# A change to a kernel

A Trainium2 kernel in raw Bass. Each change is traced through the code before it is run; then its result is given, and at the end why.

## The inputs

From the reference program:

~~~python
kernel_name = 'mk_gnn_resnorm_d2_gnn_r8_b892a2'
~~~

The reference program's inputs, by name, type and shape:

~~~text
x: float32 [12500, 32]
src: int32 [200000]
dst: int32 [200000]
edge_attr_3: float32 [200000, 3]
edge_attr_32: float32 [200000, 32]
edge_attr_4: float32 [200000, 4]
edge_weight: float32 [200000]
L0_gnn_W1: float32 [32, 64]
L0_gnn_b1: float32 [64]
L0_gnn_W2: float32 [64, 256]
L0_gnn_b2: float32 [256]
L0_gnn_si_w0: float32 [8, 8]
L0_gnn_si_w1: float32 [8, 8]
L1_gnn_w1: float32 [1, 64]
L1_gnn_b1: float32 [64]
L1_gnn_w2: float32 [64, 384]
L1_gnn_b2: float32 [384]
~~~

## The kernel

This version passes the check below. Parts that the changes do not touch are left out, as marked.

~~~python
from contextlib import ExitStack
from math import pi, sqrt
import numpy as np
import concourse.bass as bass
from concourse import mybir
F32, BF16, I32 = mybir.dt.float32, mybir.dt.bfloat16, mybir.dt.int32
ALU = mybir.AluOpType
ACT = mybir.ActivationFunctionType
AX_X = mybir.AxisListType.X
P = 128
N_NODES, N_EDGES = 12500, 200000
MUL, FEAT = 8, 32
HID = 64
TILES = 16
CHUNK = TILES * P
RING = 2
CHUNKS = -(-N_EDGES // (CHUNK * RING)) * RING
ROUNDS = CHUNKS // RING
EDGES = CHUNKS * CHUNK
SETS = 4
SET = CHUNK // SETS
GROUP_TILES = 4
GROUPS = TILES // GROUP_TILES
N_GROUPS = CHUNKS * GROUPS
GROUP = GROUP_TILES * P
BLOCKS = -(-N_NODES // P)
PASSES_ALL = BLOCKS
FAR = float(4 * BLOCKS * P)
SELF_CHUNKS = -(-BLOCKS // 4)
LN_EPS = 1e-5
MM = MUL * MUL
W_PATHS, PATHS = (4, 7), (6, 7)
HALF_TILES = (4, 2)
HALVES = tuple(TILES // h for h in HALF_TILES)
PLAN = TILES + 2 * GROUPS
PE_TILES = ((0, 8), (0, 9))
PE_HALVES = tuple(-(-PE_TILES[n][1] // HALF_TILES[n]) for n in range(2))
DVE_SUMS = (((8, 12), (12, 16)), ((9, 12), (12, 16)))
GEO = (4, 9)
FRAME_PARTS = 4
PART_TILES = CHUNKS * TILES // FRAME_PARTS
# ... lines 42 to 51 left out
class Steps:
    def __init__(self, eng, sem, base=0):
        self.eng, self.sem, self.base, self.n = eng, sem, base, 0
    def done(self, instruction):
        instruction.then_inc(self.sem, 1)
        self.n += 1
        return self.n
    def need(self, n):
        self.eng.wait_ge(self.sem, self.base + n)
BODY_STEPS, PROLOGUE_STEPS, TAIL_STEPS = (9, 10), (6, 7), (10, 12)
def build(nc, x, x_nodes, x_self, src, dst, dst_rows, sh, feat, rel, dist, identity, w1_0, b1_0, w2_0, si, w1_1, b1_1,
          w2_1, out):
    x1 = nc.dram_tensor("x1_rows", [BLOCKS * P, FEAT], F32).ap()
    frame_dram = nc.dram_tensor("frames", [P, CHUNKS * TILES * GEO[1]], F32).ap()
    off_dram = nc.dram_tensor("window_offsets", [N_GROUPS], I32).ap()
    rem_dram = nc.dram_tensor("window_remainders", [N_GROUPS], F32).ap()
    with ExitStack() as ctx:
        def sb(name, shape, dt=F32):
            return ctx.enter_context(nc.sbuf_tensor(name, shape, dt))
        def psum(name, shape, dt=F32):
            return ctx.enter_context(nc.psum_tensor(name, shape, dt))
        def sem(name):
            return ctx.enter_context(nc.semaphore(name))
        def slots(make):
            return [make(z) for z in range(RING)]
        table = sb("table", [P, BLOCKS + 1, FEAT])
        plan0 = sb("plan0", [P, CHUNKS, PLAN])
        plan = sb("plan", [P, CHUNKS, PLAN])
# ... lines 80 to 109 left out
        rem_f = sb("rem_f", [P, 4])
        src_sb = slots(lambda z: sb(f"src{z}", [P, TILES], I32))
        geo_sb = slots(lambda z: sb(f"geo{z}", [P, TILES * max(GEO)]))
        mlp_sb = slots(lambda z: sb(f"mlp{z}", [P, CHUNK]))
        rows = slots(lambda z: sb(f"rows{z}", [P, TILES, FEAT]))
        hidden = sb("hidden", [P, RING, CHUNK])
        plan_sb = slots(lambda z: sb(f"slot_plan{z}", [P, PLAN]))
        gap = sb("gap", [P, TILES, P], BF16)
        onehot = slots(lambda z: sb(f"onehot{z}", [P, TILES, P], BF16))
        last_part = slots(lambda z: sb(f"last_part{z}", [P, TILES, FEAT], BF16))
        q_sb = slots(lambda z: sb(f"q{z}", [P, TILES * PATHS[1] * MUL]))
        split = slots(lambda z: sb(f"split{z}", [P, GROUPS, 2 * FEAT]))
        msg = slots(lambda z: sb(f"msg{z}", [P, TILES, FEAT]))
        rest = slots(lambda z: sb(f"rest{z}", [P, TILES, FEAT]))
        prod = sb("prod", [P, TILES * PATHS[1] * MM])
        sums = sb("sums", [P, TILES * PATHS[1] * MUL])
        t_a = sb("t_a", [P, TILES * 9 * MUL])
        t_b = sb("t_b", [P, TILES * 9 * MUL])
# ... lines 128 to 130 left out
        acc = slots(lambda z: psum(f"acc{z}", [P, 512]))
# ... lines 132 to 157 left out
        class LayerSemaphores:
            def __init__(self, n):
                self.per_chunk = []
                def ring(name, count=1):
                    made = slots(lambda z: sem(f"l{n}_{name}{z}"))
                    self.per_chunk += [(semaphore, count) for semaphore in made]
                    return made
                self.src_loaded = ring("src_loaded", 16)
# ... lines 166 to 178 left out
                self.sums_copied = ring("sums_copied")
                self.messages_ready = ring("messages_ready")
                self.rest_ready = ring("rest_ready")
                self.parts_ready = ring("parts_ready")
                self.onehot_ready = ring("onehot_ready")
                self.scattered = ring("scattered")
                self.windows_split = ring("windows_split")
                self.dve_body = sem(f"l{n}_dve_body")
                self.dve_prologue = sem(f"l{n}_dve_prologue")
                self.dve_tail = sem(f"l{n}_dve_tail")
                self.act_steps = sem(f"l{n}_act_steps")
        layers = [LayerSemaphores(0), LayerSemaphores(1)]
        def upper(ap):
            return ap.bitcast(BF16)[:, :, 1::2]
        def products(n):
            if n == 0:
                return prod[:, 0:TILES * 6 * MM].rearrange("p (i h t c) -> p i h t c", i=MUL, h=2, t=TILES)
            return prod[:].rearrange("p (i h t c) -> p i h t c", i=MUL, h=1, t=TILES)
        def sums_by_half(n):
            h = 2 - n
            return sums[:, 0:TILES * PATHS[n] * MUL].rearrange("p (h t c) -> p h t c", h=h, t=TILES)
        block = ctx.enter_context(nc.Block())
        def passes(eng):
            eng.wait_ge(windows_known, 1)
            return eng.value_load(passes_i[0:1, 0:1], min_val=1, max_val=PASSES_ALL)
        def round_of(eng, j, i):
            return eng.snap(j * ROUNDS + (i + 1))
        def next_chunk(z, r):
            return 1 - z, r + z
        @block.sync
        def _(sp):
# ... lines 210 to 221 left out
            for s in layers:
                for semaphore, count in s.per_chunk:
                    sp.sem_inc(semaphore, count)
            sp.dma_start(rel_sb[:], rel).then_inc(loaded["rel"], 16)
            def stream(n, count):
# ... lines 227 to 257 left out
        def _(pool):
            nc.gpsimd.iota(iota[:], pattern=[[1, P]], base=0, channel_multiplier=0,
                           allow_small_or_imprecise_dtypes=True)
            nc.gpsimd.iota(iota_p[:], pattern=[[0, 1]], base=0, channel_multiplier=1,
                           allow_small_or_imprecise_dtypes=True).then_inc(iota_ready, 1)
            pool.wait_ge(iota_ready, 1)
            nc.gpsimd.memset(hidden[HID:P, :, :], 0.0).then_inc(hidden_filled, 1)
# ... lines 265 to 270 left out
            def gather(n, z, r):
                s = layers[n]
                pool.wait_ge(s.rows_read[z], r)
                pool.wait_ge(s.rows_copied[z], r)
                pool.wait_ge(s.src_loaded[z], r * 16 + 16)
                pool.sem_inc(gather_turns, 1)
                table_rows = x if n == 0 else x1
                for t in range(TILES):
                    nc.gpsimd.indirect_dma_start(
                        out=rows[z][:, t, :], out_offset=None, in_=table_rows,
                        in_offset=bass.IndirectOffsetOnAxis(ap=src_sb[z][:, t:t + 1], axis=0),
                    ).then_inc(s.rows_gathered[z], 16)
            def reset_counts(n, r):
                s = layers[n]
                for z in range(RING):
                    pool.wait_ge(s.rows_read[z], r + 1)
                    pool.wait_ge(s.rows_copied[z], r + 1)
                pool.sem_inc(gather_turns, 1)
                pool.inc_swdge_sem(s.rows_gathered, [ROUNDS * 16 * TILES] * RING, mode="sub")
                pool.sem_inc(s.counts_reset, 1)
            def gather_all(n, count):
                with pool.Fori(0, count) as j:
                    with pool.Fori(0, ROUNDS) as i:
                        r = round_of(pool, j, i)
                        for z in range(RING):
                            gather(n, z, r)
                    reset_counts(n, round_of(pool, j, ROUNDS - 1))
# ... lines 298 to 304 left out
        def _(act):
            def spread_windows():
                act.wait_ge(windows_known, 1)
                act.dma_start(rem_dram.rearrange("(r c) -> r c", c=4), rem_f[0:N_GROUPS // 4, :]
                             ).then_inc(windows_stored, 16)
                act.dma_start(off_dram.rearrange("(r c) -> r c", c=4), off_i[0:N_GROUPS // 4, :]
                             ).then_inc(windows_stored, 16)
                act.wait_ge(windows_stored, 32)
                act.dma_start(rem_sb[:], rem_dram.unsqueeze(0).broadcast_to([P, N_GROUPS])).then_inc(loaded["rem"], 16)
                act.dma_start(offs0[:, GROUPS:], off_dram.unsqueeze(0)).then_inc(loaded["offs"], 16)
            def store_frames():
                act.wait_ge(lengths_squared, 1)
                lengths = work[:, 0:CHUNKS * TILES]
                nc.scalar.activation(lengths, lengths, ACT.Sqrt).then_inc(lengths_ready, 1)
                for part in range(FRAME_PARTS):
                    cols = PART_TILES * GEO[1]
                    act.wait_ge(frames_ready, part + 1)
                    act.dma_start(frame_dram[:, part * cols:(part + 1) * cols],
                                  prod[:, part % 2 * cols:part % 2 * cols + cols]).then_inc(frames_stored[part % 2], 16)
            def hide(n, z, r, half):
                s = layers[n]
                c0 = half * 2 * SET
                if half == 0:
                    act.wait_ge(s.weights_ready[z], r * HALVES[n])
                if n == 0:
                    act.wait_ge(s.hidden_summed[z], r * 2 + half + 1)
                    nc.scalar.activation(hidden[0:HID, z, c0:c0 + SET], hps[0:HID, :], ACT.Relu,
                                         bias=b1_sb[0:HID, 0:1])
                    nc.scalar.activation(hidden[0:HID, z, c0 + SET:c0 + 2 * SET], hps[HID:P, :], ACT.Relu,
                                         bias=b1_sb[HID:P, 0:1]).then_inc(s.hidden_ready[z], 1)
                else:
                    if half == 0:
                        act.wait_ge(s.mlp_loaded[z], r * 16 + 16)
                    nc.scalar.activation(hidden[0:HID, z, c0:c0 + 2 * SET], mlp_sb[z][0:HID, c0:c0 + 2 * SET],
                                         ACT.Relu, bias=b1_sb[0:HID, 1:2], scale=w1c_sb[:, 0:1]
                                         ).then_inc(s.hidden_ready[z], 1)
            def load_geo(n, k, z, r):
                s = layers[n]
                act.wait_ge(s.geo_used[z], r)
                if n == 0:
                    act.dma_start(geo_sb[z][:, 0:TILES * GEO[0]], sh[bass.ds(k, 1)].rearrange("k p c -> p (k c)")
                                  ).then_inc(s.geo_loaded[z], 16)
                else:
                    act.dma_start(geo_sb[z][:], frame_dram[:, bass.ds(k * (TILES * GEO[1]), TILES * GEO[1])]
                                  ).then_inc(s.geo_loaded[z], 16)
            def copy_rows(n, i, z, r):
                s = layers[n]
                act.wait_ge(s.weights_used[z], r * HALVES[n])
                act.wait_ge(s.rows_gathered[z], i * (16 * TILES) + 16 * TILES)
                s_ = rows[z][:, :, 0:MUL]
                if n == 0:
                    qa = q_sb[z][:, 0:TILES * 3 * MUL].rearrange("p (t a i) -> p t a i", t=TILES, a=3)
                    nc.scalar.activation(qa[:, :, 2, :], s_, ACT.Copy).then_inc(s.rows_copied[z], 1)
                else:
                    q = q_sb[z][:].rearrange("p (t a i) -> p t a i", t=TILES, i=MUL)
                    nc.scalar.activation(q[:, :, 0, :], s_, ACT.Copy)
                    nc.scalar.activation(q[:, :, 2, :], s_, ACT.Copy).then_inc(s.rows_copied[z], 1)
            def complete_q(z, r):
                s = layers[1]
                q = q_sb[z][:].rearrange("p (t a i) -> p t a i", t=TILES, i=MUL)
                act.wait_ge(s.rows_read[z], r + 1)
                nc.scalar.activation(q[:, :, 1, :], q[:, :, 3, :], ACT.Copy).then_inc(s.q_completed[z], 1)
            def copy_plan(n, k, z, r, steps):
                act.wait_ge(layers[n].windows_split[z], r)
                steps.done(nc.scalar.activation(plan_sb[z][:], plan[:, bass.ds(k, 1), :].rearrange("p k c -> p (k c)"),
                                                ACT.Copy))
            def distances(n, z, r, half, steps):
                s = layers[n]
                if half == 0:
                    steps.need(steps.n)
                    act.wait_ge(s.onehot_ready[1 - z], r + z)
                for t in range(half * TILES // 2, (half + 1) * TILES // 2):
                    ins = nc.scalar.activation(gap[:, t, :], iota[:], ACT.Abs, bias=plan_sb[z][:, t:t + 1])
                steps.done(ins)
            def one_hots(n, z, steps):
                s = layers[n]
                for half in range(2):
                    steps.need(steps.n - 1 + half)
                    t0, t1 = half * TILES // 2, (half + 1) * TILES // 2
                    ins = nc.scalar.activation(onehot[z][:, t0:t1, :], gap[:, t0:t1, :], ACT.Relu, scale=-1.0, bias=1.0)
                ins.then_inc(s.onehot_ready[z], 1)
            def copy_sums(n, z, r):
                s = layers[n]
                a, b = PE_TILES[n]
                cols = (b - a) * PATHS[n] * MUL
                act.wait_ge(s.products_summed[z], r + 1)
                nc.scalar.activation(sums_by_half(n)[:, :, a:b, :],
                                     red[:, 0:cols].rearrange("p (h t c) -> p h t c", h=2 - n, t=b - a), ACT.Copy
                                     ).then_inc(s.sums_copied[z], 1)
            def split_windows(n, z, r):
                s = layers[n]
                act.wait_ge(s.scattered[z], r + 1)
                for g in range(GROUPS):
                    for w in range(2):
                        ins = nc.scalar.activation(split[z][:, g, w * FEAT:(w + 1) * FEAT],
                                                   acc[z][:, g * FEAT:(g + 1) * FEAT], ACT.Identity,
                                                   scale=plan_sb[z][:, TILES + g * 2 + w:TILES + g * 2 + w + 1])
                ins.then_inc(s.windows_split[z], 1)
            def loop(n, count):
                s = layers[n]
                def body(i, z, r, last, steps):
                    k = i * RING + z
                    z1, r1 = next_chunk(z, r)
                    tail = last and z == RING - 1
                    if not tail:
                        copy_plan(n, k + 1, z1, r1, steps)
                        if n == 0:
                            copy_rows(n, i + z, z1, r1)
                        distances(n, z1, r1, 0, steps)
                    if not last:
                        load_geo(n, k + RING, z, r + 1)
                    if not tail:
                        distances(n, z1, r1, 1, steps)
                        if n == 0:
                            one_hots(n, z1, steps)
                    if not last:
                        hide(n, z, r + 1, 0)
                        if n == 1:
                            hide(n, z, r + 1, 1)
                    if n == 1:
                        if not tail:
                            one_hots(n, z1, steps)
                        if not last:
                            copy_rows(n, i + 1, z, r + 1)
                    if n == 0:
                        split_windows(n, z, r)
                        if not last:
                            hide(n, z, r + 1, 1)
                    if n == 1 and not last:
                        complete_q(z, r + 1)
                    if not tail:
                        copy_sums(n, z1, r1)
                    if n == 1:
                        split_windows(n, z, r)
                with act.Fori(0, count) as j:
                    r0 = round_of(act, j, 0)
                    steps = Steps(act, s.act_steps, (r0 - 1) * (RING * 3))
                    act.wait_ge(s.counts_reset, j + 1)
                    for z in range(RING):
                        load_geo(n, z, z, r0)
                    for z in range(RING):
                        for half in range(2):
                            hide(n, z, r0, half)
                    act.wait_ge(windows_moved, (0 if n == 0 else count + 1) + j + 1)
                    copy_plan(n, 0, 0, r0, steps)
                    copy_rows(n, 0, 0, r0)
                    if n == 1:
                        complete_q(0, r0)
                    for half in range(2):
                        distances(n, 0, r0, half, steps)
                    one_hots(n, 0, steps)
                    if n == 1:
                        copy_rows(n, 0, 1, r0)
                    copy_sums(n, 0, r0)
                    if n == 1:
                        complete_q(1, r0)
                    with act.Fori(0, ROUNDS - 1) as i:
# ... lines 462 to 469 left out
            def deviations(n):
                act.wait_ge(var_ready, n + 1)
                nc.scalar.activation(node_b[:], node_a[:], ACT.Sqrt, scale=1.0 / FEAT, bias=eps[:, 0:1]
                                     ).then_inc(std_ready, 1)
# ... lines 474 to 487 left out
        def _(pe):
            pe.wait_ge(loaded["self"], 32)
            for r in range(-(-SELF_CHUNKS // 4)):
                if r >= 4:
                    pe.wait_ge(self_added, r - 3)
                for c in range(4 * r, min(4 * r + 4, SELF_CHUNKS)):
                    col = (r % 4) * 512 + (c % 4) * P
                    ins = nc.tensor.matmul(wps[:, col:col + P], xs[:, c, :], si_sb[:], start=True, stop=True)
                ins.then_inc(self_ready, 1)
            def sum_hidden(n, z, r, half):
                s = layers[n]
                if half == 0:
                    pe.wait_ge(s.mlp_loaded[z], r * 16 + 16)
                    pe.wait_ge(s.hidden_ready[1 - z], (r + z) * 2)
                else:
                    pe.wait_ge(s.hidden_ready[z], r * 2 + 1)
                nc.tensor.matmul(hps[:], w1_sb[:, half, :], mlp_sb[z][:, 0:SET], start=True, stop=True
                                 ).then_inc(s.hidden_summed[z], 1)
            def weigh(n, z, r, halves, first=False):
                s = layers[n]
                H, T = HALVES[n], HALF_TILES[n]
                w2 = w2_sb[n][:].rearrange("p a c -> p (a c)")
                for q in halves:
                    if q == 0 or q == H // 2:
                        pe.wait_ge(s.hidden_ready[z], r * 2 + (1 if q == 0 else 2))
                    if q >= 2:
                        pe.wait_ge(s.weights_used[z], r * H + (q - 1))
                    elif first:
                        pe.wait_ge(s.weights_used[1 - z], r * H)
                    else:
                        pe.wait_ge(s.weights_used[1 - z], (r + z) * H + (q - 1))
                    for t in range(T):
                        col = (q % 2) * 1024 + t * (1024 // T)
                        e0 = (q * T + t) * P
                        ins = nc.tensor.matmul(wps[:, col:col + W_PATHS[n] * MM], hidden[:, z, e0:e0 + P], w2,
                                               start=True, stop=True)
                    ins.then_inc(s.weights_ready[z], 1)
            def sum_products(n, z, r):
                s = layers[n]
                a, b = PE_TILES[n]
                cols = (b - a) * PATHS[n] * MUL
                pr = products(n)
                pe.wait_ge(s.weights_used[z], r * HALVES[n] + PE_HALVES[n])
                pe.wait_ge(s.sums_copied[1 - z], r + z)
                for i in range(MUL):
                    ins = nc.tensor.matmul(red[:, 0:cols], ident[:], pr[:, i, :, a:b, :], start=(i == 0),
                                           stop=(i == MUL - 1))
                ins.then_inc(s.products_summed[z], 1)
            def scatter(n, z, r):
                s = layers[n]
                pe.wait_ge(s.onehot_ready[z], r + 1)
                pe.wait_ge(s.parts_ready[z], r + 1)
                pe.wait_ge(s.windows_split[z], r)
                cut = (upper(msg[z][:]), upper(rest[z][:]), last_part[z][:])
                for t in range(TILES):
                    g, tg = divmod(t, GROUP_TILES)
                    for part in range(3):
                        ins = nc.tensor.matmul(acc[z][:, g * FEAT:(g + 1) * FEAT], onehot[z][:, t, :],
                                               cut[part][:, t, :], start=(tg == 0 and part == 0),
                                               stop=(tg == GROUP_TILES - 1 and part == 2))
                ins.then_inc(s.scattered[z], 1)
            def loop(n, count):
                H = HALVES[n]
                def body(z, r, last):
                    z1, r1 = next_chunk(z, r)
                    if last and z == RING - 1:
                        scatter(n, z, r)
                        return
                    if n == 0:
                        weigh(n, z1, r1, range(2, H))
                        if not last:
                            sum_hidden(n, z, r + 1, 0)
                        scatter(n, z, r)
                        if not last:
                            sum_hidden(n, z, r + 1, 1)
                        sum_products(n, z1, r1)
                        if not last:
                            weigh(n, z, r + 1, (0, 1))
                    else:
                        weigh(n, z1, r1, range(2, H - 2))
                        sum_products(n, z1, r1)
                        weigh(n, z1, r1, range(H - 2, H))
                        if not last:
                            weigh(n, z, r + 1, (0, 1))
                        scatter(n, z, r)
                with pe.Fori(0, count) as j:
                    r0 = round_of(pe, j, 0)
                    if n == 0:
                        for half in range(2):
                            sum_hidden(n, 0, r0, half)
                    weigh(n, 0, r0, (0, 1), True)
                    if n == 0:
                        for half in range(2):
                            sum_hidden(n, 1, r0, half)
                    weigh(n, 0, r0, range(2, H))
                    sum_products(n, 0, r0)
                    weigh(n, 1, r0, (0, 1))
                    with pe.Fori(0, ROUNDS - 1) as i:
                        r = round_of(pe, j, i)
                        for z in range(RING):
                            body(z, r, False)
                    r = round_of(pe, j, ROUNDS - 1)
                    for z in range(RING):
                        body(z, r, True)
            pe.wait_ge(loaded["weights"], 64)
            pe.wait_ge(consts_ready, 1)
            pe.wait_ge(w2_scaled, 1)
            pe.wait_ge(hidden_filled, 2)
            count = passes(pe)
            loop(0, count)
            loop(1, count)
        @block.vector
        def _(dve):
            st = Steps(dve, setup_steps)
            def chain(instruction):
                st.need(st.done(instruction))
            ROWS = N_GROUPS // 4
# ... lines 605 to 662 left out
            def by_chunk(ap):
                return ap.rearrange("p (k t) -> p k t", t=TILES)
# ... lines 665 to 720 left out
            def vec_im(ap):
                return ap.rearrange("p t (i m) -> p t i m", m=3)
            def vec_mi(ap):
                return ap.rearrange("p t (i m) -> p t m i", m=3)
            def q_a(z):
                return q_sb[z][:, 0:TILES * 3 * MUL].rearrange("p (t a i) -> p t a i", t=TILES, a=3)
            def q_b(z):
                return q_sb[z][:, TILES * 3 * MUL:TILES * 6 * MUL].rearrange("p (t m i) -> p t m i", t=TILES, m=3)
            def q_all(z):
                return q_sb[z][:].rearrange("p (t a i) -> p t a i", t=TILES, i=MUL)
            def harmonics(z):
                return geo_sb[z][:, 0:TILES * GEO[0]].rearrange("p (t c) -> p t c", c=GEO[0])
            def frames(z):
                return geo_sb[z][:].rearrange("p (t f m) -> p t f m", t=TILES, m=3)
            def sums_of(n, half=0):
                return sums_by_half(n)[:, half].rearrange("p t (a o) -> p t a o", o=MUL)
            def multiply(n, z, r, q):
                s = layers[n]
                T = HALF_TILES[n]
                t0 = q * T
                C = PATHS[n] * MM
                w = wps[:, (q % 2) * 1024:(q % 2) * 1024 + 1024].rearrange("p (t c) -> p t c", t=T)
                pr = products(n)
                dve.wait_ge(s.weights_ready[z], r * HALVES[n] + q + 1)
                if n == 0:
                    nc.vector.tensor_tensor(
                        pr[:, :, 1, t0:t0 + T, :].rearrange("p i t (m o) -> p t m i o", m=3),
                        w[:, :, 3 * MM:4 * MM].rearrange("p t (i o) -> p t i o", o=MUL).unsqueeze(2)
                        .broadcast_to([P, T, 3, MUL, MUL]),
                        q_b(z)[:, t0:t0 + T].unsqueeze(4).broadcast_to([P, T, 3, MUL, MUL]), ALU.mult)
                    if q == 0:
                        dve.wait_ge(s.rows_copied[z], r + 1)
                    ins = nc.vector.tensor_tensor(
                        pr[:, :, 0, t0:t0 + T, :].rearrange("p i t (a o) -> p t a i o", a=3),
                        w[:, :, 0:3 * MM].rearrange("p t (a i o) -> p t a i o", a=3, o=MUL),
                        q_a(z)[:, t0:t0 + T].unsqueeze(4).broadcast_to([P, T, 3, MUL, MUL]), ALU.mult)
                else:
                    if q == 0:
                        dve.wait_ge(s.q_completed[z], r + 1)
                    ins = nc.vector.tensor_tensor(
                        pr[:, :, 0, t0:t0 + T, :].rearrange("p i t (a o) -> p t a i o", a=7),
                        w[:, :, 0:C].rearrange("p t (a i o) -> p t a i o", a=7, o=MUL),
                        q_all(z)[:, t0:t0 + T].unsqueeze(4).broadcast_to([P, T, 7, MUL, MUL]), ALU.mult)
                ins.then_inc(s.weights_used[z], 1)
            def sum_tiles(n, z, r, which, st):
                s = layers[n]
                t0, t1 = DVE_SUMS[n][which]
                dve.wait_ge(s.weights_used[z], r * HALVES[n] + -(-t1 // HALF_TILES[n]))
                st.done(nc.vector.tensor_reduce(
                    sums_by_half(n)[:, :, t0:t1, :], products(n)[:, :, :, t0:t1, :].rearrange("p i h t c -> p h t c i"),
                    AX_X, ALU.add))
            def cut_message(n, z, r):
                s = layers[n]
                dve.wait_ge(s.messages_ready[z], r + 1)
                nc.vector.tensor_tensor(rest[z][:], msg[z][:], upper(msg[z][:]), ALU.subtract).then_inc(s.rest_ready[z], 1)
            def cut_rest(n, z, r):
                s = layers[n]
                dve.wait_ge(s.rest_ready[z], r + 1)
                nc.vector.tensor_tensor(last_part[z][:], rest[z][:], upper(rest[z][:]), ALU.subtract
                                        ).then_inc(s.parts_ready[z], 1)
            def project(n, i, z, r, st):
                s = layers[n]
                dve.wait_ge(s.geo_loaded[z], r * 16 + 16)
                dve.wait_ge(s.rows_gathered[z], i * (16 * TILES) + 16 * TILES)
                v_ = rows[z][:, :, MUL:FEAT]
                if n == 0:
                    ins = nc.vector.tensor_tensor(
                        vec_im(t_a[:, 0:TILES * 3 * MUL].rearrange("p (t c) -> p t c", t=TILES)), vec_im(v_),
                        harmonics(z)[:, :, 1:4].unsqueeze(2).broadcast_to([P, TILES, MUL, 3]), ALU.mult)
                else:
                    ins = nc.vector.tensor_tensor(
                        t_a[:].rearrange("p (t f i m) -> p t f i m", t=TILES, f=3, m=3),
                        vec_im(v_).unsqueeze(2).broadcast_to([P, TILES, 3, MUL, 3]),
                        frames(z).unsqueeze(3).broadcast_to([P, TILES, 3, MUL, 3]), ALU.mult)
                return st.done(ins)
            def project_sum(n, z):
                s = layers[n]
                if n == 0:
                    ins = nc.vector.tensor_reduce(
                        q_a(z)[:, :, 1, :], t_a[:, 0:TILES * 3 * MUL].rearrange("p (t i m) -> p t i m", t=TILES, m=3),
                        AX_X, ALU.add)
                else:
                    ins = nc.vector.tensor_reduce(
                        q_sb[z][:].rearrange("p (t c) -> p t c", t=TILES)[:, :, 3 * MUL:6 * MUL],
                        t_a[:].rearrange("p (t c m) -> p t c m", t=TILES, m=3), AX_X, ALU.add)
                ins.then_inc(s.rows_read[z], 1)
            def scale_rows(z, st):
                sh0 = harmonics(z)[:, :, 0:1]
                st.done(nc.vector.tensor_tensor(q_a(z)[:, :, 0, :], rows[z][:, :, 0:MUL],
                                                sh0.broadcast_to([P, TILES, MUL]), ALU.mult))
                return st.done(nc.vector.tensor_tensor(q_b(z), vec_mi(rows[z][:, :, MUL:FEAT]),
                                                       sh0.unsqueeze(3).broadcast_to([P, TILES, 3, MUL]), ALU.mult))
            def differ(z, r, st):
                dve.wait_ge(layers[1].rows_read[z], r + 1)
                q = q_all(z)
                return st.done(nc.vector.tensor_tensor(q[:, :, 6, :], q[:, :, 4, :], q[:, :, 5, :], ALU.subtract))
            def add_window(g, cols, z, st):
                if g:
                    st.need(add_window.last)
                window = flat[:, bass.ds(cols[g], 2 * FEAT)]
                add_window.last = st.done(nc.vector.tensor_tensor(window, window, split[z][:, g, :], ALU.add))
            def load_columns(k):
                _, cols = nc.values_load_multi_w_load_instructions(
                    offs[0:1, bass.ds(k * GROUPS, GROUPS)], engines=(mybir.EngineType.DVE,), min_val=0,
                    max_val=(BLOCKS - 1) * FEAT)
                return cols
            def body0(i, z, r, st, tail):
                s = layers[0]
                k = i * RING + z
                z1, r1 = next_chunk(z, r)
                sm, sm_v = sums_of(0, 0), sums_of(0, 1)
                cols = load_columns(k)
                if not tail:
                    projected = project(0, i + z, z1, r1, st)
                st.need(0)
                dve.wait_ge(s.windows_split[z1], r + z)
                add_window(0, cols, z1, st)
                add_window(1, cols, z1, st)
                if not tail:
                    scaled = scale_rows(z1, st)
                add_window(2, cols, z1, st)
                if not tail:
                    st.need(projected)
                    project_sum(0, z1)
                along = t_b[:, 0:TILES * 3 * MUL].rearrange("p (t o m) -> p t o m", t=TILES, m=3)
                dve.wait_ge(s.sums_copied[z], r + 1)
                nc.vector.tensor_tensor(
                    along, sm[:, :, 2, :].unsqueeze(3).broadcast_to([P, TILES, MUL, 3]),
                    harmonics(z)[:, :, 1:4].unsqueeze(2).broadcast_to([P, TILES, MUL, 3]), ALU.mult
                ).then_inc(s.geo_used[z], 1)
                nc.vector.tensor_tensor(msg[z][:, :, 0:MUL], sm[:, :, 0, :], sm[:, :, 1, :], ALU.add)
                add_window(3, cols, z1, st)
                dve.wait_ge(s.geo_used[z], r + 1)
                nc.vector.tensor_tensor(
                    vec_im(msg[z][:, :, MUL:FEAT]), along, sm_v.rearrange("p t m o -> p t o m"), ALU.add
                ).then_inc(s.messages_ready[z], 1)
                if not tail:
                    st.need(scaled)
# ... lines 859 to 869 left out
            def prologue0(r, st):
                projected = project(0, 0, 0, r, st)
                scaled = scale_rows(0, st)
                st.need(projected)
                project_sum(0, 0)
                st.need(scaled)
                dve.wait_ge(layers[0].rows_read[0], r + 1)
                for q in range(HALVES[0]):
                    multiply(0, 0, r, q)
                for which in range(len(DVE_SUMS[0])):
                    sum_tiles(0, 0, r, which, st)
            def body1(i, z, r, st, last, tail):
# ... lines 882 to 915 left out
                    multiply(1, z1, r1, 5)
                cut_message(1, z, r)
                if not last:
                    projected = project(1, i + 1, z, r + 1, st)
                cut_rest(1, z, r)
                cols = load_columns(k)
                dve.wait_ge(s.windows_split[z1], r + z)
                add_window(0, cols, z1, st)
                if not last:
                    st.need(projected)
                    project_sum(1, z)
                add_window(1, cols, z1, st)
                if not tail:
                    sum_tiles(1, z1, r1, 0, st)
                add_window(2, cols, z1, st)
                if not tail:
                    multiply(1, z1, r1, 6)
                add_window(3, cols, z1, st)
                if not tail:
                    multiply(1, z1, r1, 7)
                if not last:
                    differ(z, r + 1, st)
                if not tail:
                    sum_tiles(1, z1, r1, 1, st)
            def prologue1(r, st):
                for z in range(RING):
                    st.need(project(1, 0, z, r, st))
                    project_sum(1, z)
                    st.need(differ(z, r, st))
                for q in range(HALVES[1]):
                    multiply(1, 0, r, q)
                for which in range(len(DVE_SUMS[1])):
                    sum_tiles(1, 0, r, which, st)
            def body(n, i, z, r, st, last, tail):
                if n == 0:
                    body0(i, z, r, st, tail)
                else:
                    body1(i, z, r, st, last, tail)
            def loop(n, count):
                s = layers[n]
                with dve.Fori(0, count) as j:
                    r0 = round_of(dve, j, 0)
                    st = Steps(dve, s.dve_prologue, j * PROLOGUE_STEPS[n])
                    dve.wait_ge(s.counts_reset, j + 1)
                    st.need(st.done(nc.vector.memset(split[1][:], 0.0)))
                    (prologue0, prologue1)[n](r0, st)
                    assert st.n == PROLOGUE_STEPS[n], ("prologue", n, st.n)
                    st.need(st.n)
                    dve.sem_inc(dve_turns, 1)
                    bodies = CHUNKS - 1
                    with dve.Fori(0, ROUNDS - 1) as i:
                        r = round_of(dve, j, i)
                        for z in range(RING):
                            st = Steps(dve, s.dve_body, j * (bodies * BODY_STEPS[n])
                                       + i * (RING * BODY_STEPS[n]) + (z + 1) * BODY_STEPS[n])
                            body(n, i, z, r, st, False, False)
                            assert st.n == BODY_STEPS[n], ("body", n, st.n)
                    r = round_of(dve, j, ROUNDS - 1)
                    st = Steps(dve, s.dve_body, j * (bodies * BODY_STEPS[n]) + bodies * BODY_STEPS[n])
                    body(n, ROUNDS - 1, 0, r, st, True, False)
                    for _ in range(st.n, BODY_STEPS[n]):
                        st.done(dve.nop())
                    st.need(st.n)
                    dve.sem_inc(dve_turns, 1)
                    st = Steps(dve, s.dve_tail, j * TAIL_STEPS[n])
                    body(n, ROUNDS - 1, 1, r, st, True, True)
                    cols = load_columns(CHUNKS)
                    dve.wait_ge(s.windows_split[1], r + 1)
                    st.need(st.n)
                    for g in range(GROUPS):
                        add_window(g, cols, 1, st)
                    st.need(st.n)
                    dve.wait_ge(s.onehot_ready[1], r + 1)
                    st.done(nc.vector.tensor_scalar(offs[:], offs[:], FEAT, None, ALU.add))
                    st.done(nc.vector.tensor_scalar(plan[:, :, 0:TILES], plan[:, :, 0:TILES], float(P), None, ALU.add))
                    assert st.n == TAIL_STEPS[n], ("tail", n, st.n)
                    st.need(st.n)
                    dve.nop().then_inc(windows_moved, 1)
            def first_windows():
                st.done(nc.vector.tensor_copy(offs[:], offs0[:]))
                chain(nc.vector.tensor_copy(plan[:], plan0[:]))
                dve.nop().then_inc(windows_moved, 1)
            def normalize(n):
# ... lines 999 to 1004 left out
                chain(nc.vector.tensor_tensor(sq_, nodes, nodes, ALU.mult))
                nc.vector.tensor_reduce(node_a[:], sq_, AX_X, ALU.add).then_inc(var_ready, 1)
                dve.wait_ge(std_ready, n + 1)
                chain(nc.vector.reciprocal(node_c[:], node_b[:]))
# ... lines 1009 to 1021 left out
_OUT = ((N_NODES, FEAT), "float32")
def kernel(x, src, dst, edge_attr_3, edge_attr_32, edge_attr_4, edge_weight, L0_gnn_W1, L0_gnn_b1, L0_gnn_W2,
# ... lines 1024 to 1026 left out
    def padded(a, n, value):
        a = np.asarray(a)
        return np.concatenate([a, np.full((n - a.shape[0], *a.shape[1:]), value, a.dtype)])
    def by_partition(a):
        return np.swapaxes(a.reshape(CHUNKS, TILES, P, *a.shape[1:]), 1, 2)
    def all_by_partition(a):
        return np.swapaxes(by_partition(a), 0, 1).reshape(P, CHUNKS * TILES, *a.shape[1:])
# ... lines 1034 to 1041 left out
    S = np.zeros((4, FEAT, 4, FEAT), np.float32)
# ... lines 1043 to 1046 left out
    def with_bias(w, b, paths):
        cols = np.concatenate([c.ravel() for c in paths])
        out = np.zeros((P, len(cols)), np.float32)
        out[:HID] = np.asarray(w)[:, cols]
        out[HID] = np.asarray(b)[cols]
        return out.reshape(P, len(paths), MM)
# ... lines 1053 to 1078 left out
    args, ins = {}, {}
    for name, a in arrays.items():
        ins[f"in_{name}"] = np.ascontiguousarray(a)
        args[name] = nc.dram_tensor(f"in_{name}", a.shape, mybir.dt.from_np(a.dtype), kind="ExternalInput").ap()
    out = nc.dram_tensor("out_0", _OUT[0], F32, kind="ExternalOutput").ap()
# ... lines 1084 to 1087 left out
~~~

## The check

Each version is built for the chip and then run in the instruction-level simulator with its race detector on. The run must end, and the outputs must be finite and agree with the reference within bounds. A version can fail by a data race, a semaphore race, a deadlock, NaN or inf, wrong values, a read of memory that it has not written, or a refusal by the build. The simulator fills memory that was never written with NaN and refuses most reads of bytes that still belong to an earlier tile.

## Change 1, to the kernel above

~~~diff
--- before.py
+++ after.py
@@ -58,7 +58,7 @@
         return self.n
     def need(self, n):
         self.eng.wait_ge(self.sem, self.base + n)
-BODY_STEPS, PROLOGUE_STEPS, TAIL_STEPS = (9, 10), (6, 7), (10, 12)
+BODY_STEPS, PROLOGUE_STEPS, TAIL_STEPS = (9, 10), (7, 8), (10, 12)
 def build(nc, x, x_nodes, x_self, src, dst, dst_rows, sh, feat, rel, dist, identity, w1_0, b1_0, w2_0, si, w1_1, b1_1,
           w2_1, out):
     x1 = nc.dram_tensor("x1_rows", [BLOCKS * P, FEAT], F32).ap()
@@ -113,12 +113,12 @@
         mlp_sb = slots(lambda z: sb(f"mlp{z}", [P, CHUNK]))
         rows = slots(lambda z: sb(f"rows{z}", [P, TILES, FEAT]))
         hidden = sb("hidden", [P, RING, CHUNK])
-        plan_sb = slots(lambda z: sb(f"slot_plan{z}", [P, PLAN]))
+        plan_sb = slots(lambda z: sb(f"slot_plan{z}", [P, TILES]))
+        mask_sb = slots(lambda z: sb(f"slot_masks{z}", [P, 2 * GROUPS]))
         gap = sb("gap", [P, TILES, P], BF16)
         onehot = slots(lambda z: sb(f"onehot{z}", [P, TILES, P], BF16))
         last_part = slots(lambda z: sb(f"last_part{z}", [P, TILES, FEAT], BF16))
         q_sb = slots(lambda z: sb(f"q{z}", [P, TILES * PATHS[1] * MUL]))
-        split = slots(lambda z: sb(f"split{z}", [P, GROUPS, 2 * FEAT]))
         msg = slots(lambda z: sb(f"msg{z}", [P, TILES, FEAT]))
         rest = slots(lambda z: sb(f"rest{z}", [P, TILES, FEAT]))
         prod = sb("prod", [P, TILES * PATHS[1] * MM])
@@ -182,7 +182,8 @@
                 self.parts_ready = ring("parts_ready")
                 self.onehot_ready = ring("onehot_ready")
                 self.scattered = ring("scattered")
-                self.windows_split = ring("windows_split")
+                self.windows_added = ring("windows_added")
+                self.masks_copied = ring("masks_copied")
                 self.dve_body = sem(f"l{n}_dve_body")
                 self.dve_prologue = sem(f"l{n}_dve_prologue")
                 self.dve_tail = sem(f"l{n}_dve_tail")
@@ -365,9 +366,13 @@
                 act.wait_ge(s.rows_read[z], r + 1)
                 nc.scalar.activation(q[:, :, 1, :], q[:, :, 3, :], ACT.Copy).then_inc(s.q_completed[z], 1)
             def copy_plan(n, k, z, r, steps):
-                act.wait_ge(layers[n].windows_split[z], r)
-                steps.done(nc.scalar.activation(plan_sb[z][:], plan[:, bass.ds(k, 1), :].rearrange("p k c -> p (k c)"),
-                                                ACT.Copy))
+                act.wait_ge(layers[n].onehot_ready[z], r)
+                steps.done(nc.scalar.activation(plan_sb[z][:], plan[:, bass.ds(k, 1), 0:TILES].rearrange(
+                    "p k c -> p (k c)"), ACT.Copy))
+            def copy_masks(n, k, z, r):
+                act.wait_ge(layers[n].windows_added[z], r)
+                nc.scalar.activation(mask_sb[z][:], plan[:, bass.ds(k, 1), TILES:PLAN].rearrange("p k c -> p (k c)"),
+                                     ACT.Copy).then_inc(layers[n].masks_copied[z], 1)
             def distances(n, z, r, half, steps):
                 s = layers[n]
                 if half == 0:
@@ -391,15 +396,6 @@
                 nc.scalar.activation(sums_by_half(n)[:, :, a:b, :],
                                      red[:, 0:cols].rearrange("p (h t c) -> p h t c", h=2 - n, t=b - a), ACT.Copy
                                      ).then_inc(s.sums_copied[z], 1)
-            def split_windows(n, z, r):
-                s = layers[n]
-                act.wait_ge(s.scattered[z], r + 1)
-                for g in range(GROUPS):
-                    for w in range(2):
-                        ins = nc.scalar.activation(split[z][:, g, w * FEAT:(w + 1) * FEAT],
-                                                   acc[z][:, g * FEAT:(g + 1) * FEAT], ACT.Identity,
-                                                   scale=plan_sb[z][:, TILES + g * 2 + w:TILES + g * 2 + w + 1])
-                ins.then_inc(s.windows_split[z], 1)
             def loop(n, count):
                 s = layers[n]
                 def body(i, z, r, last, steps):
@@ -426,16 +422,13 @@
                             one_hots(n, z1, steps)
                         if not last:
                             copy_rows(n, i + 1, z, r + 1)
-                    if n == 0:
-                        split_windows(n, z, r)
-                        if not last:
-                            hide(n, z, r + 1, 1)
+                    if n == 0 and not last:
+                        hide(n, z, r + 1, 1)
                     if n == 1 and not last:
                         complete_q(z, r + 1)
                     if not tail:
                         copy_sums(n, z1, r1)
-                    if n == 1:
-                        split_windows(n, z, r)
+                    copy_masks(n, k, z, r)
                 with act.Fori(0, count) as j:
                     r0 = round_of(act, j, 0)
                     steps = Steps(act, s.act_steps, (r0 - 1) * (RING * 3))
@@ -537,7 +530,7 @@
                 s = layers[n]
                 pe.wait_ge(s.onehot_ready[z], r + 1)
                 pe.wait_ge(s.parts_ready[z], r + 1)
-                pe.wait_ge(s.windows_split[z], r)
+                pe.wait_ge(s.windows_added[z], r)
                 cut = (upper(msg[z][:]), upper(rest[z][:]), last_part[z][:])
                 for t in range(TILES):
                     g, tg = divmod(t, GROUP_TILES)
@@ -814,11 +807,23 @@
                 dve.wait_ge(layers[1].rows_read[z], r + 1)
                 q = q_all(z)
                 return st.done(nc.vector.tensor_tensor(q[:, :, 6, :], q[:, :, 4, :], q[:, :, 5, :], ALU.subtract))
-            def add_window(g, cols, z, st):
+            def add_window(n, g, cols, z, r, st):
+                s = layers[n]
                 if g:
                     st.need(add_window.last)
+                else:
+                    dve.wait_ge(s.scattered[z], r)
+                    dve.wait_ge(s.masks_copied[z], r)
                 window = flat[:, bass.ds(cols[g], 2 * FEAT)]
-                add_window.last = st.done(nc.vector.tensor_tensor(window, window, split[z][:, g, :], ALU.add))
+                for w in range(2):
+                    part = window[:, w * FEAT:(w + 1) * FEAT]
+                    ins = nc.vector.scalar_tensor_tensor(
+                        out=part, in0=acc[z][:, g * FEAT:(g + 1) * FEAT],
+                        scalar=mask_sb[z][:, g * 2 + w:g * 2 + w + 1], in1=part, op0=ALU.mult, op1=ALU.add)
+                add_window.last = st.done(ins)
+                if g == GROUPS - 1:
+                    st.need(add_window.last)
+                    dve.sem_inc(s.windows_added[z], 1)
             def load_columns(k):
                 _, cols = nc.values_load_multi_w_load_instructions(
                     offs[0:1, bass.ds(k * GROUPS, GROUPS)], engines=(mybir.EngineType.DVE,), min_val=0,
@@ -833,12 +838,11 @@
                 if not tail:
                     projected = project(0, i + z, z1, r1, st)
                 st.need(0)
-                dve.wait_ge(s.windows_split[z1], r + z)
-                add_window(0, cols, z1, st)
-                add_window(1, cols, z1, st)
+                add_window(0, 0, cols, z1, r + z, st)
+                add_window(0, 1, cols, z1, r + z, st)
                 if not tail:
                     scaled = scale_rows(z1, st)
-                add_window(2, cols, z1, st)
+                add_window(0, 2, cols, z1, r + z, st)
                 if not tail:
                     st.need(projected)
                     project_sum(0, z1)
@@ -849,7 +853,7 @@
                     harmonics(z)[:, :, 1:4].unsqueeze(2).broadcast_to([P, TILES, MUL, 3]), ALU.mult
                 ).then_inc(s.geo_used[z], 1)
                 nc.vector.tensor_tensor(msg[z][:, :, 0:MUL], sm[:, :, 0, :], sm[:, :, 1, :], ALU.add)
-                add_window(3, cols, z1, st)
+                add_window(0, 3, cols, z1, r + z, st)
                 dve.wait_ge(s.geo_used[z], r + 1)
                 nc.vector.tensor_tensor(
                     vec_im(msg[z][:, :, MUL:FEAT]), along, sm_v.rearrange("p t m o -> p t o m"), ALU.add
@@ -919,18 +923,17 @@
                     projected = project(1, i + 1, z, r + 1, st)
                 cut_rest(1, z, r)
                 cols = load_columns(k)
-                dve.wait_ge(s.windows_split[z1], r + z)
-                add_window(0, cols, z1, st)
+                add_window(1, 0, cols, z1, r + z, st)
                 if not last:
                     st.need(projected)
                     project_sum(1, z)
-                add_window(1, cols, z1, st)
+                add_window(1, 1, cols, z1, r + z, st)
                 if not tail:
                     sum_tiles(1, z1, r1, 0, st)
-                add_window(2, cols, z1, st)
+                add_window(1, 2, cols, z1, r + z, st)
                 if not tail:
                     multiply(1, z1, r1, 6)
-                add_window(3, cols, z1, st)
+                add_window(1, 3, cols, z1, r + z, st)
                 if not tail:
                     multiply(1, z1, r1, 7)
                 if not last:
@@ -957,7 +960,8 @@
                     r0 = round_of(dve, j, 0)
                     st = Steps(dve, s.dve_prologue, j * PROLOGUE_STEPS[n])
                     dve.wait_ge(s.counts_reset, j + 1)
-                    st.need(st.done(nc.vector.memset(split[1][:], 0.0)))
+                    st.done(nc.vector.memset(mask_sb[1][:], 0.0))
+                    st.need(st.done(nc.vector.memset(acc[1][:, 0:GROUPS * FEAT], 0.0)))
                     (prologue0, prologue1)[n](r0, st)
                     assert st.n == PROLOGUE_STEPS[n], ("prologue", n, st.n)
                     st.need(st.n)
@@ -980,10 +984,9 @@
                     st = Steps(dve, s.dve_tail, j * TAIL_STEPS[n])
                     body(n, ROUNDS - 1, 1, r, st, True, True)
                     cols = load_columns(CHUNKS)
-                    dve.wait_ge(s.windows_split[1], r + 1)
                     st.need(st.n)
                     for g in range(GROUPS):
-                        add_window(g, cols, 1, st)
+                        add_window(n, g, cols, 1, r + 1, st)
                     st.need(st.n)
                     dve.wait_ge(s.onehot_ready[1], r + 1)
                     st.done(nc.vector.tensor_scalar(offs[:], offs[:], FEAT, None, ALU.add))
~~~

### Trace

1. The hunks, in order.
- `PROLOGUE_STEPS` goes from (6, 7) to (7, 8).
- `plan_sb[z]` shrinks to [P, 16]. New `mask_sb[z]` is [P, 8]. `split` is removed.
- Semaphore ring `windows_split` becomes `windows_added` and `masks_copied`.
- ACT `copy_plan` waits on `onehot_ready[z]` and copies columns 0:16. New `copy_masks` copies columns 16:24.
- ACT `split_windows` is removed, and `copy_masks` closes every body.
- PE `scatter` waits on `windows_added[z]`.
- DVE `add_window` reads PSUM `acc[z]` with a mask scalar, and increments `windows_added`.
- `body0`, `body1` and the tail pass n and a round to it. The prologue memsets `mask_sb[1]` and `acc[1]`.

2. Step counts. The prologue adds one `st.done`, so 7 and 8 agree. `add_window` still makes one `st.done` per group, so the body and tail counts hold.

3. Operands. `scalar_tensor_tensor` has one PSUM tensor input, one SBUF tensor input and a [P, 1] scalar. The Trainium skill allows VectorE one tensor input from PSUM. All operands start at partition 0, and the fp32 memset of PSUM is a 4-byte write. These are legal. SBUF shrinks.

4. First use. DVE body k=0 (z=0, r=1) adds slot 1: `scattered[1] >= 1` and `masks_copied[1] >= 1`. The per-chunk semaphores start at their count of 1 through `sp.sem_inc(semaphore, count)`, and rounds start at 1, so both pass. `acc[1]` and `mask_sb[1]` were memset and waited for in the prologue. No unwritten bytes are read.

5. Counts of `windows_added`. Slot 0 starts at 1 and gains one for each real chunk. Slot 1 gains one more, from the dummy add in body 0: it holds 2 before any real chunk of slot 1 is added. Every wait on `windows_added[1]` is therefore one add too weak. Does another chain cover each one?
- `scatter(1, 2)` waits for 2, which the dummy satisfies. It also waits for `parts_ready[1]` of chunk 3, made in DVE body 3. The add of chunk 1 ended in DVE body 2 with `st.need(add_window.last)`. Ordered.
- `copy_masks` for chunk k in an ordinary body follows `copy_sums` of chunk k+1. That needs multiplies from DVE body k, after the adds of body k-1, which read the old masks of chunk k-2. Ordered.
- The tail body remains, taken in step 8.

6. Removed waits. The old `copy_plan` held `act.wait_ge(layers[n].windows_split[z], r)`. `split_windows` followed `scattered`, so this wait also told ACT that the PE had finished reading `onehot[z]`. The new wait is on `onehot_ready[z]`, which ACT increments itself and which says nothing of the PE. What now stops `one_hots` for chunk k+1 from overwriting `onehot[(k+1)%2]` while `scatter` of chunk k-1 reads it?
Layer 0: PE body k-1 runs `scatter(n, z, r)` before `sum_products(n, z1, r1)`. ACT body k-1 waits for that sum in `copy_sums`, and the Trainium skill has matmuls complete in program order. ACT body k comes later. Ordered.

7. Layer 1: the PE order is `weigh(.., range(2, H - 2))`, `sum_products`, `weigh(.., range(H - 2, H))`, `weigh(n, z, r + 1, (0, 1))`, and only then `scatter`. So `products_summed` precedes `scatter`.
In ordinary bodies ACT also passes `load_geo`, whose `geo_used` increment for layer 1 lies in left-out lines of `body1`. The last round avoids that uncertainty. Let L be the last chunk (slot 1). ACT body L-1 has z=0, `last` true and `tail` false, so it skips `load_geo` and `hide`. It runs `copy_plan`, both `distances`, then `one_hots` for L, which writes `onehot[1]`. The earlier reader is `scatter` of chunk L-2.
The ACT waits before that write:
- `copy_plan`: `onehot_ready[1]`, from ACT itself.
- `distances`: `onehot_ready[0]`, from ACT itself.
- End of ACT body L-2: `complete_q` of chunk L needs `rows_read`, made by `project_sum(1, z)` after `add_window` 0 in DVE body L-2. `copy_sums` of L-1 needs five multiplies. `copy_masks` of L-2 needs an add from DVE body L-3 or earlier.

None of them names `scattered` for L-2. On the PE that scatter stands behind `weigh` of chunk L, halves 0 and 1, which wait for `weights_used` of L-1 at 7 and 8. Those are `multiply(1, z1, r1, 6)` and `multiply(1, z1, r1, 7)`, issued in DVE body L-2 after `add_window` 2 and 3, later than the `project_sum` that releases ACT. Nothing holds ACT back until the PE has read `onehot[1]`. An ACT write and a PE read of the same SBUF bytes are unordered.

8. The tail masks in layer 1. ACT's tail body does only `copy_masks(n, k, z, r)` for L, writing `mask_sb[1]`. Its wait `windows_added[1] >= r` is one too weak by step 5: it is met when chunk L-4 is added. The old masks, of L-2, are read by the adds in DVE body L-1. Before it ACT has `copy_sums` of L, needing five multiplies, and `copy_masks` of L-1, needing an add from DVE body L-2. Only halves 6 and 7 of the eight are printed after the adds begin, so the first five precede them. ACT may overwrite `mask_sb[1]` before or during those adds: a second unordered pair, able to put wrong masks into the sums. In layer 0 the multiplies needed by the chunk's `copy_sums` follow the adds by the printed order of `body0` up to its left-out end.

9. Deadlock. DVE body k needs `scattered` and masks of k-1. `copy_masks` of k-1 needs `copy_sums` of k, fed by multiplies in DVE body k-1. In layer 1, `sum_products` needs five halves, done before the adds. In layer 0, `hide` half 1 waits on a PE matmul after `scatter`, as ACT formerly waited for scatter at that place. No cycle appears.

10. PSUM banks. Each `acc[z]` is 512 fp32, a whole bank. DVE reads `acc[z1]` after `scattered`, and the next `scatter` into it follows `parts_ready` from a later body. The prologue memset of `acc[1]` follows the tail adds of the previous pass. No collision.

11. Weighing. Layer 0 looks ordered. In layer 1 the lost link from `scattered` to `one_hots` leaves `onehot` open to overwriting, and the extra count of slot 1 leaves the last `mask_sb[1]` open. Both are data races. Wrong values could follow, but the race detector should meet the unordered access first. The forecast is a failure by a data race on SBUF.

Verdict before the run: it fails with a data race (chance of passing: 4 in 100).

### Result

The version failed with a data race.

~~~text
RaceCondition: Single-core race (core 0)
READ(onehot1) without proper synchronization with prior op WRITE(onehot1) which is Activation instruction #5298, but this READ is only synchronized with Activation instructions through #5272.
Prior Instruction I-1172 : ACT Activation wait:S[l1_act_steps]>=R[Activation_tmp_1169] out=[dt.bfloat16@onehot1_set:[[2048, 128], [1, 1024]]] in=[dt.bfloat16@gap_set:[[2048, 128], [1, 1024]], 1, -1, 0] func=ActivationFunctionType.Relu 
Current Instruction I-1943 :  PE Matmult wait:S[l1_windows_added1]>=R[PE_tmp_1767] out=[dt.float32@acc1_set:[[512, 128], [1, 32]]] in=[dt.bfloat16@msg1_set+1:[[1024, 128], [2, 32]], dt.bfloat16@onehot1_set:[[2048, 128], [1, 128]]] start_tensor_calc=True stop_tensor_calc=False tile_size=(128, 128) tile_position=(0, 0) 
~~~

## Trying a fix

Step 7 found this: `READ(onehot1)` is a layer 1 `scatter` matmul, synchronized through Activation #5272, against `one_hots` write #5298. `copy_plan` needs `scattered[z]`, the first link before that write. Steps 5 and 8's surplus counts also go: slot 1 waits for `r + z`, its tail add uncounted.

~~~diff
--- before.py
+++ after.py
@@ -367,9 +367,9 @@
                 nc.scalar.activation(q[:, :, 1, :], q[:, :, 3, :], ACT.Copy).then_inc(s.q_completed[z], 1)
             def copy_plan(n, k, z, r, steps):
-                act.wait_ge(layers[n].onehot_ready[z], r)
+                act.wait_ge(layers[n].scattered[z], r)
                 steps.done(nc.scalar.activation(plan_sb[z][:], plan[:, bass.ds(k, 1), 0:TILES].rearrange(
                     "p k c -> p (k c)"), ACT.Copy))
             def copy_masks(n, k, z, r):
-                act.wait_ge(layers[n].windows_added[z], r)
+                act.wait_ge(layers[n].windows_added[z], r + z)
                 nc.scalar.activation(mask_sb[z][:], plan[:, bass.ds(k, 1), TILES:PLAN].rearrange("p k c -> p (k c)"),
                                      ACT.Copy).then_inc(layers[n].masks_copied[z], 1)
@@ -531,5 +531,5 @@
                 pe.wait_ge(s.onehot_ready[z], r + 1)
                 pe.wait_ge(s.parts_ready[z], r + 1)
-                pe.wait_ge(s.windows_added[z], r)
+                pe.wait_ge(s.windows_added[z], r + z)
                 cut = (upper(msg[z][:]), upper(rest[z][:]), last_part[z][:])
                 for t in range(TILES):
@@ -808,5 +808,5 @@
                 q = q_all(z)
                 return st.done(nc.vector.tensor_tensor(q[:, :, 6, :], q[:, :, 4, :], q[:, :, 5, :], ALU.subtract))
-            def add_window(n, g, cols, z, r, st):
+            def add_window(n, g, cols, z, r, st, counted=True):
                 s = layers[n]
                 if g:
@@ -822,5 +822,5 @@
                         scalar=mask_sb[z][:, g * 2 + w:g * 2 + w + 1], in1=part, op0=ALU.mult, op1=ALU.add)
                 add_window.last = st.done(ins)
-                if g == GROUPS - 1:
+                if g == GROUPS - 1 and counted:
                     st.need(add_window.last)
                     dve.sem_inc(s.windows_added[z], 1)
@@ -987,5 +987,5 @@
                     st.need(st.n)
                     for g in range(GROUPS):
-                        add_window(n, g, cols, 1, r + 1, st)
+                        add_window(n, g, cols, 1, r + 1, st, False)
                     st.need(st.n)
                     dve.wait_ge(s.onehot_ready[1], r + 1)
~~~

`scattered[z] >= r` orders each `one_hots` after the PE read of its slot. Slot 1 of `windows_added` now gains `ROUNDS` per pass, dummy included, so `r + z` names the preceding add exactly, also in later passes. The new waits need only earlier bodies, so no cycle appears. The tail's own `st.need(st.n)` still covers its adds. Left-out lines of `body1` and PSUM reads on the DVE remain the main risk. Chance of passing: 85 in 100.

The patched version passed the check.

The run confirms the patch (not run on a chip): no race, deadlock or wrong value. It cures the `onehot` fault. The wait in `copy_plan` also holds `distances`, which does not touch `onehot[z]`, so that overlap with `scatter` is given up; a wait with the round passed, placed in `one_hots`, would hold less. The `windows_added` hunks were not tested alone, so the run does not show that they are needed; the reason for them is step 8's reading of the code.

## Why change 1 failed

The old `split_windows` waited for `scattered`, and `copy_plan` then waited for `windows_split`. ACT thus reached a slot's next `one_hots` only after the scatter that read that slot. The new wait is on `onehot_ready`, which ACT increments after its own writes. In layer 1 ACT had not waited for that scatter before the increment, so the count says nothing of the PE's read. `windows_split` was also incremented by ACT, but only after a wait on `scattered`.

A chip could be harmed too: the Trainium skill says engines run in parallel and synchronise only through semaphores (not run). The rule comes from the code and that page.

The trace in hindsight. The trace's forecast was right. Steps 6 and 7 decided it: the lost `scattered` link, then layer 1's PE order and the last round.

Step 5 is false in "Every wait on `windows_added[1]` is therefore one add too weak": slot 1 gains ROUNDS + 1 per pass, so in the second pass a wait is two too weak. Step 8 repeats this: its wait is one too weak, and met by the add of L-4, in the first pass alone.

The result confirms step 7 but leaves step 8's `mask_sb[1]` race unreported. The patched version lacks that fault: slot 1 still starts at 1, the dummy add makes 2, the waits ask for `r + z`, and the final add increments nothing, so the tail `copy_masks` waits for the add of L-2.

Step 8's layer 0 remark rests on `body0`'s left-out end, and `geo_used` in step 7 was left unseen.

To carry over. When a change removes an engine's block that held a wait on another engine's completion, check which later accesses relied on that wait, in each layer's order and in the last round where other waits are skipped.
